# A change to a kernel

A Trainium2 kernel in raw Bass. Each change is traced through the code before it is run; then its result is given, and at the end why.

## The inputs

From the reference program:

~~~python
kernel_name = 'mk_xattn_ffn_d2_seqx_r4_e722a4'
~~~

The reference program's inputs, by name, type and shape:

~~~text
x: float32 [4, 512, 512]
ctx_1024: float32 [4, 512, 256]
fside_BxSx2_0: float32 [4, 512, 2]
L0_xattn_Wq: float32 [128, 256]
L0_xattn_bq: float32 [128]
L0_xattn_Wk: float32 [128, 256]
L0_xattn_bk: float32 [128]
L0_ffn_router_weight: float32 [512]
L0_ffn_router_bias: float32 [1]
L0_ffn_w1: float32 [512, 2048]
L0_ffn_b1: float32 [2048]
L0_ffn_w2: float32 [2048, 512]
L0_ffn_b2: float32 [512]
L1_xattn_Wq: float32 [512, 512]
L1_xattn_Wkv: float32 [256, 1024]
L1_xattn_Wout: float32 [512, 512]
L1_xattn_bout: float32 [512]
L1_ffn_weight: float32 [512, 512]
L1_ffn_bias: float32 [512]
~~~

## The kernel

This version passes the check below. Parts that the changes do not touch are left out, as marked.

~~~python
from contextlib import ExitStack
import concourse.bass as bass
import concourse.mybir as mybir
import numpy as np
F32 = mybir.dt.float32
F32R = mybir.dt.float32r
ACT = mybir.ActivationFunctionType
ALU = mybir.AluOpType
AX = mybir.AxisListType
P = 128
B, S, D = 4, 512, 512
C = 256
DQK = 128
DFF = 2048
H, HD = 32, 16
NT = S // P
KF = D // P
KC = C // P
FB = DFF // 512
W = 512
LN_EPS = 1e-5
TERNARY_EPS = 1e-10
ROPE_BASE = 10000.0
HALF = 4
QUADS = H // 4
PAIRS = 2
ROW_MAX = 48
RING = 4
NQ = B * QUADS
A_PER = 18
A_RING = 3
E_BANK = 4
# ... lines 33 to 49 left out
V_NUMBER = {}
# ... lines 51 to 58 left out
V_PER = 18 * C2_BODY
def build(nc, t):
    with ExitStack() as ctx:
        def sb(name, shape, dt=F32, stack=ctx):
            return stack.enter_context(nc.sbuf_tensor(name, shape, dt))
        def sem(name):
            return ctx.enter_context(nc.semaphore(name))
        banks = ctx.enter_context(nc.psum_tensor("banks", [P, 8, W], F32))
# ... lines 67 to 72 left out
        router = sb("router", [P, B * NT])
        mv = sb("mv", [P, NT, 2])
        stats = sb("stats", [P, NT, 6])
        rstd = sb("rstd", [P, NT])
        minus_half = sb("minus_half", [P, NT])
        small = sb("small", [P, 4 * NT])
        scl = sb("scl", [P, 4])
        cosd = sb("cosd", [P, B * NT, 2 * HALF, 2])
        sind = sb("sind", [P, B * NT, 2 * HALF, 2])
        ones = cosd[:].rearrange("p t f e -> p (t f e)")[:, 0:P]
        ab = ExitStack()
        x2h = sb("x2h", [P, B, KF, S], F32R, ab)
        x2l = sb("x2l", [P, B, KF, S], F32R, ab)
        ph_a = ExitStack()
        xn1 = sb("xn1", [P, NT, D], F32, ph_a)
        xn2 = sb("xn2", [P, NT, D], F32, ph_a)
        xth = sb("xth", [P, KF, S], F32R, ph_a)
        xtl = sb("xtl", [P, KF, S], F32R, ph_a)
        ct = sb("ct", [P, KC, S], F32, ph_a)
        cth = sb("cth", [P, KC, S], F32R, ph_a)
        ctl = sb("ctl", [P, KC, S], F32R, ph_a)
        qh, ql, kh, kl = (sb(n, [P, S], F32R, ph_a) for n in ("qh", "ql", "kh", "kl"))
        att = sb("att", [P, NT, S], F32, ph_a)
        atth = sb("atth", [P, NT, S], F32R, ph_a)
        attl = sb("attl", [P, NT, S], F32R, ph_a)
        wqk = sb("wqk", [P, 2, KC, DQK], F32, ph_a)
        wqkh = sb("wqkh", [P, 2, KC, DQK], F32R, ph_a)
        wqkl = sb("wqkl", [P, 2, KC, DQK], F32R, ph_a)
        bqk = sb("bqk", [P, 2], F32, ph_a)
        rw = sb("rw_sb", [P, D], F32, ph_a)
        b2 = sb("b2_sb", [P, D], F32, ph_a)
        pos = sb("pos_sb", [P, B * NT, 2], F32, ph_a)
        ang = sb("ang", [P, 2, B * NT, 2, HALF], F32, ph_a)
        turns = sb("turns", [P, 2 * B * NT * 2 * HALF], F32, ph_a)
        nmax = sb("nmax", [P, NT], F32, ph_a)
        rsum = sb("rsum", [P, NT], F32, ph_a)
        scratch = sb("scratch", [P, D], F32, ph_a)
        ph_a.close()
        ph_b = ExitStack()
        even = [sb(n, [P, KF, 512], F32R, ph_b) for n in ("w1h0", "w1l0", "w2h0", "w2l0")]
        odd = [sb(n, [P, KF, 512], F32R, ph_b) for n in ("w1h1", "w1l1", "w2h1", "w2l1")]
        w1h, w1l, w2h, w2l = zip(even, odd)
        wst = sb("wst", [P, 4, 2, 512], F32, ph_b)
        g = sb("g", [P, 4, S], F32, ph_b)
        gh = sb("gh", [P, 4, S], F32R, ph_b)
        gl = sb("gl", [P, 4, S], F32R, ph_b)
# ... lines 119 to 130 left out
        tok = sb("tok", [P, NT, D], F32, ph_c1)
# ... lines 132 to 164 left out
        ftok = sb("ftok", [P, NT, D])
        fth = sb("fth", [P, KF, S], F32R)
        ftl = sb("ftl", [P, KF, S], F32R)
        ld_const, ld_x, ld_ct = sem("ld_const"), sem("ld_x"), sem("ld_ct")
        tab, tab_sin = sem("tab"), sem("tab_sin")
        wqk_hi, wqk_lo = sem("wqk_hi"), sem("wqk_lo")
        ln_stats, ln_agg, ln_eps, ln_rstd, ln_xn = (sem("ln_" + n) for n in ("stats", "agg", "eps", "rstd", "xn"))
        ct_hi, ct_lo = sem("ct_hi"), sem("ct_lo")
        a_ready, a_free, a_hi = sem("a_ready"), sem("a_free"), sem("a_hi")
        e_ready, e_max, e_exp, e_rec, e_att = (sem("e_" + n) for n in ("ready", "max", "exp", "rec", "att"))
        rt_z, rt_exp, rt_den, rt_w, x_res, x_b2 = (sem(n) for n in ("rt_z", "rt_exp", "rt_den", "rt_w", "x_res", "x_b2"))
# ... lines 176 to 188 left out
        cw_ld, cw_hi, cw_lo, ld_cb = sem("cw_ld"), sem("cw_hi"), sem("cw_lo"), sem("ld_cb")
        tn_sum, tn_all, tn_scale, tn_done = (sem("tn_" + n) for n in ("sum", "all", "scale", "done"))
        at_copy, o_ready, o_free, o_hi = sem("at_copy"), sem("o_ready"), sem("o_free"), sem("o_hi")
        bo_done = sem("bo_done")
        x_bias, st_out = sem("x_bias"), sem("st_out")
        block = ctx.enter_context(nc.Block())
        def f32(ap):
            return ap.bitcast(F32)
        def r32(ap):
            return ap.bitcast(F32R)
        STARTED = tuple((s, 1) for s in (f1_gelu, f2_free, g_lo, g_hi, q_ready, rope_done, dt_lo, ln_xn)) + (
            (q_free, 4), (v_copied, 4))
        N_CONST = 10
        def wait_apart(eng, sem_, value):
            value = eng.to_reg(value)
            eng.wait_ge(ld_const, 16 * N_CONST)
            eng.wait_ge(sem_, value)
        def three(ah, al, bh, bl):
            return ((ah, bh), (ah, bl), (al, bh))
        A_HEAD = 10
        HI_HEAD, HI_PER = 10, 14
        def a_first(j):
            return A_HEAD + A_PER * j
        def hi_first(j):
            return HI_HEAD + HI_PER * j
        def a_slot(n0, n):
            return (n if isinstance(n0, int) and n0 == 0 else A_HEAD + n) % A_RING
        def o_first(b):
            return 16 * b - 8
        def tile_of(b, i):
            return x[:, bass.ds(NT * b + i, 1), :].rearrange("p o n -> p (o n)")
        @block.sync
        def _(sp):
# ... lines 222 to 231 left out
                sp.dma_start(ct[:], t["ctx"][b].rearrange("(k p) n -> p k n", p=P)).then_inc(ld_ct, 16)
                sp.dma_start(x[:, NT * b:NT * (b + 1), :], t["x"][b].rearrange("(i p) d -> p i d", p=P)).then_inc(ld_x, 16)
                sp.wait_ge(ld_x, 16 * (b + 1))
            sp.wait_ge(x_b2, NT * B)
            sp.wait_ge(a_ready, a_first(B - 1) + 8)
            def wait_slot(n):
                if n >= 4:
                    sp.wait_ge(w_hi, 2 * (n - 3))
                    sp.wait_ge(w_lo, 2 * (n - 3))
# ... lines 241 to 291 left out
        def _(pe):
            def transposes(dst_bank, src, rows=P):
                for i in range(NT):
                    last = pe.transpose(dst_bank[0:rows, i * P:(i + 1) * P], src(i), ident[:])
                return last
            def product(dst, terms):
                for n, (a_, b_) in enumerate(terms):
                    last = pe.matmul(dst, a_, b_, start=(n == 0), stop=(n == len(terms) - 1))
                return last
# ... lines 301 to 303 left out
            def a_bank(n0, n):
                first = n0 + n - A_RING + 1
                if not isinstance(first, int) or first > 0:
                    pe.wait_ge(a_free, first)
                return bank[a_slot(n0, n)]
            def qk_energy(b, n0, n):
                pe.wait_ge(ct_hi, b + 1)
                pe.wait_ge(ct_lo, b + 1)
                for j in range(2):
                    product(a_bank(n0, n + j), [m for k in range(KC) for m in three(
                        wqkh[:, j, k, :], wqkl[:, j, k, :], cth[:, k, :], ctl[:, k, :])]).then_inc(a_ready, 1)
                pe.wait_ge(a_free, n0 + n + 2)
                for i in range(NT):
                    rows = slice(i * P, (i + 1) * P)
                    if not isinstance(b, int):
                        pe.wait_ge(e_exp, NT * b)
                    product(bank[E_BANK + i], three(qh[:, rows], ql[:, rows], kh[:], kl[:])).then_inc(e_ready, 1)
            def transposed(src, ready, value, n0, n):
                pe.wait_ge(ready, value)
                for k in range(KF):
                    transposes(a_bank(n0, n + k), lambda i: src[:, i, k * P:(k + 1) * P]).then_inc(a_ready, 1)
            def ln_att(n0):
                pe.wait_ge(a_free, n0)
                for i in range(NT):
                    rows = slice(i * P, (i + 1) * P)
                    product(a_bank(n0, i), [m for k in range(NT) for m in three(
                        xth[:, k, rows], xtl[:, k, rows], atth[:, k, :], attl[:, k, :])]).then_inc(a_ready, 1)
            qk_energy(0, 0, 0)
            transposed(xn1, ln_xn, 1 + NT, 0, 2)
            transposed(att, e_att, NT, 0, 6)
            with pe.Fori(0, B - 1) as j:
                n0 = a_first(j)
                ln_att(n0)
                qk_energy(j + 1, n0, 4)
                transposed(xn1, ln_xn, 1 + NT * (2 * j + 2), n0, 6)
                transposed(xn2, ln_xn, 1 + NT * (2 * j + 3), n0, 10)
                transposed(att, e_att, NT * (j + 2), n0, 14)
            n0 = a_first(B - 1)
            ln_att(n0)
            transposed(xn2, ln_xn, 1 + NT * 2 * B, n0, 4)
            pe.wait_ge(a_free, a_first(B - 1) + 8)
            pe.wait_ge(e_exp, NT * B)
# ... lines 346 to 485 left out
            def feed_forward(freed):
                pe.wait_ge(o_free, freed)
                for i in range(NT):
                    rows = slice(i * P, (i + 1) * P)
                    product(bank[4 + i], [m for k in range(KF) for m in (
                        (fth[:, k, rows], tern[:, k, :]), (ftl[:, k, rows], tern[:, k, :]))]).then_inc(o_ready, 1)
# ... lines 492 to 503 left out
            feed_forward(16 * B - 4)
        @block.scalar
        def _(act):
            act.wait_ge(ld_const, 16 * N_CONST)
            act.activation(wqkh[:], wqk[:], ACT.Copy).then_inc(wqk_hi, 1)
            def split_ct(b):
                act.wait_ge(ld_ct, 16 * (b + 1))
                act.activation(cth[:], ct[:], ACT.Copy).then_inc(ct_hi, 1)
            def a_group(n0, n):
                act.wait_ge(a_ready, n0 + n + 1)
                return bank[a_slot(n0, n)]
            def softmax(b, n0, n):
                for j, dst in enumerate((qh, kh)):
                    act.activation(dst[:], a_group(n0, n + j), ACT.Identity, bias=bqk[:, j:j + 1]).then_inc(a_hi, 1)
                for i in range(NT):
                    act.wait_ge(e_max, NT * b + i + 1)
                    act.activation(att[:, i, :], bank[E_BANK + i], ACT.Exp, bias=nmax[:, i:i + 1],
                                   accum_out=rsum[:, i:i + 1]).then_inc(e_exp, 1)
            def hi_parts(dst, n0, n):
                for k in range(KF):
                    act.activation(dst(k), a_group(n0, n + k), ACT.Copy).then_inc(a_hi, 1)
            def router_exp(b):
                act.wait_ge(rt_z, NT * (b + 1))
                act.activation(small[:, NT:2 * NT], small[:, 0:NT], ACT.Exp, scale=-1.0,
                               bias=minus_rb[:, 0:1]).then_inc(rt_exp, 1)
            split_ct(0)
            softmax(0, 0, 0)
            hi_parts(lambda k: xth[:, k, :], 0, 2)
            hi_parts(lambda k: atth[:, k, :], 0, 6)
            with act.Fori(0, B - 1) as j:
                n0 = a_first(j)
                act.wait_ge(e_ready, NT * (j + 1))
                split_ct(j + 1)
                softmax(j + 1, n0, 4)
                hi_parts(lambda k: xth[:, k, :], n0, 6)
                hi_parts(lambda k: x2h[:, bass.ds(j, 1), k, :].rearrange("p o n -> p (o n)"), n0, 10)
                hi_parts(lambda k: atth[:, k, :], n0, 14)
                router_exp(j)
            hi_parts(lambda k: x2h[:, B - 1, k, :], a_first(B - 1), 4)
            router_exp(B - 1)
            act.wait_ge(tab, 8)
            for n, dst in ((0, cosd), (1, sind)):
                a_ = ang[:, n].rearrange("p t a f -> p t (a f)")
                act.activation(dst[:, :, :, 0], a_, ACT.Sin, scale=1.0 if n == 0 else -1.0).then_inc(tab_sin, 1)
                act.activation(dst[:, :, :, 1], a_, ACT.Sin).then_inc(tab_sin, 1)
            act.wait_ge(a_free, a_first(B - 1) + 8)
            act.wait_ge(x_b2, NT * B)
            act.wait_ge(tab_sin, 4)
            for fb in range(FB):
                with act.Fori(0, B) as b:
                    it = b + fb * B
# ... lines 555 to 561 left out
            def split_dt(b):
                act.wait_ge(dt_ld, 16 * (b + 1))
                act.activation(dth[:], dt_[:], ACT.Copy).then_inc(dt_hi, 1)
            def c1_batch(b, more):
                for k in range(KF):
                    act.wait_ge(q_ready, 1 + 16 * b + 4 + k + 1)
                    act.activation(yth[:, k, :], bank[4 + k], ACT.Copy).then_inc(q_hi, 1)
                for i in range(NT):
                    act.wait_ge(q_ready, 1 + 16 * b + 8 + i + 1)
                    act.activation(vr[:, bass.ds(QUADS * b, QUADS), i, :],
                                   bank[i].rearrange("p (q n) -> p q n", q=QUADS), ACT.Copy).then_inc(v_copied, 1)
                if more:
                    split_dt(b + 1)
            split_dt(0)
            with act.Fori(0, B - 1) as b:
                c1_batch(b, True)
            c1_batch(B - 1, False)
            def event(it, kind, q, n):
# ... lines 580 to 614 left out
            def copy_att(b):
                act.activation(atok[:].rearrange("p i (q n) -> p i q n", q=QUADS),
                               qr[:, bass.ds(QUADS * b, QUADS), :, :].rearrange("p q i n -> p i q n"),
                               ACT.Copy).then_inc(at_copy, 1)
            def hi_o(dst, n0, first_bank):
                for k in range(KF):
                    act.wait_ge(o_ready, n0 + k + 1)
                    act.activation(dst[:, k, :], bank[first_bank + k], ACT.Copy).then_inc(o_hi, 1)
            act.wait_ge(v_free, len(V_NUMBER))
            copy_att(0)
            hi_o(ath, 0, 0)
            copy_att(1)
            with act.Fori(1, B - 1) as b:
                hi_o(ath, o_first(b), 0)
                hi_o(fth, o_first(b) + 4, 4)
                copy_att(b + 1)
            hi_o(ath, o_first(B - 1), 0)
            hi_o(fth, o_first(B - 1) + 4, 4)
            hi_o(fth, 16 * B - 8, 4)
        @block.vector
        def _(dve):
            def ln_statistics(n, b):
                for i in range(NT):
                    dve.bn_stats(stats[:, i, :], tile_of(b, i)).then_inc(ln_stats, 1)
                for i in range(NT):
                    if isinstance(n, int):
                        dve.wait_ge(ln_stats, NT * n + i + 1)
                    else:
                        wait_apart(dve, ln_stats, NT * n + i + 1)
                    dve.bn_aggr(mv[:, i, :], stats[:, i, :]).then_inc(ln_agg, 1)
            def ln_apply(n, b, dst):
                dve.wait_ge(ln_rstd, n + 1)
                for i in range(NT):
                    dve.tensor_scalar(dst[:, i, :], tile_of(b, i), mv[:, i, 0:1], rstd[:, i:i + 1],
                                      ALU.subtract, ALU.mult).then_inc(ln_xn, 1)
            def a_bank(n0, n):
                return bank[a_slot(n0, n)]
            def low_parts(dst, dst_hi, n0, n, h0, h):
                for k in range(KF):
                    dve.wait_ge(a_hi, h0 + h + k + 1)
                    dve.tensor_tensor(dst(k), a_bank(n0, n + k), f32(dst_hi(k)), ALU.subtract).then_inc(a_free, 1)
            def low_qk(n0, n, h0, h):
                for j, (dst, dst_hi) in enumerate(((ql, qh), (kl, kh))):
                    dve.wait_ge(a_hi, h0 + h + j + 1)
                    dve.scalar_tensor_tensor(dst[:], a_bank(n0, n + j), bqk[:, j:j + 1], f32(dst_hi[:]),
                                             ALU.add, ALU.subtract).then_inc(a_free, 1)
            def maxima(b):
                for i in range(NT):
                    dve.wait_ge(e_ready, NT * b + i + 1)
                    dve.tensor_reduce(nmax[:, i:i + 1], bank[E_BANK + i], AX.X, ALU.max, negate=True).then_inc(e_max, 1)
            def normalise(b):
                for i in range(NT):
                    dve.wait_ge(e_exp, NT * b + i + 1)
                    dve.reciprocal(small[:, 12 + i:13 + i], rsum[:, i:i + 1]).then_inc(e_rec, 1)
                for i in range(NT):
                    dve.wait_ge(e_rec, NT * b + i + 1)
                    dve.tensor_scalar(att[:, i, :], att[:, i, :], small[:, 12 + i:13 + i], None, ALU.mult).then_inc(e_att, 1)
            def add_att(b, n0):
                for i in range(NT):
                    dve.wait_ge(a_ready, n0 + i + 1)
                    dve.tensor_tensor(tile_of(b, i), a_bank(n0, i), tile_of(b, i), ALU.add).then_inc(a_free, 1)
                if isinstance(b, int):
                    dve.wait_ge(a_free, n0 + NT)
                else:
                    wait_apart(dve, a_free, n0 + NT)
            def router_scores(b):
                dve.wait_ge(ln_xn, 1 + NT * (2 * b + 3) if not isinstance(b, int) else 1 + NT * 2 * B)
                for i in range(NT):
                    if i:
                        dve.wait_ge(rt_z, NT * b + i)
                    dve.tensor_tensor_reduce(scratch[:], xn2[:, i, :], rw[:], 1.0, 0.0, ALU.mult, ALU.add,
                                             small[:, i:i + 1]).then_inc(rt_z, 1)
            def router_weight(b):
                dve.wait_ge(rt_exp, b + 1)
                dve.tensor_scalar(small[:, 2 * NT:3 * NT], small[:, NT:2 * NT], 1.0, None, ALU.add).then_inc(rt_den, 1)
                dve.wait_ge(rt_den, b + 1)
                dve.reciprocal(router[:, bass.ds(NT * b, NT)], small[:, 2 * NT:3 * NT]).then_inc(rt_w, 1)
                dve.wait_ge(rt_w, b + 1)
                for i in range(NT):
                    dve.wait_ge(x_res, NT * b + i + 1)
                    dve.scalar_tensor_tensor(tile_of(b, i), b2[:], router[:, bass.ds(NT * b + i, 1)], tile_of(b, i),
                                             ALU.mult, ALU.add).then_inc(x_b2, 1)
            dve.wait_ge(ld_const, 16 * N_CONST)
            dve.tensor_scalar(minus_rb[:], rb[:], -1.0, None, ALU.mult)
            dve.wait_ge(ld_x, 16)
            ln_statistics(0, 0)
            ln_apply(0, 0, xn1)
            low_qk(0, 0, 0, 0)
            maxima(0)
            low_parts(lambda k: xtl[:, k, :], lambda k: xth[:, k, :], 0, 2, 0, 2)
            normalise(0)
            low_parts(lambda k: attl[:, k, :], lambda k: atth[:, k, :], 0, 6, 0, 6)
            with dve.Fori(0, B - 1) as j:
                n0, h0 = a_first(j), hi_first(j)
                wait_apart(dve, ld_x, 16 * (j + 2))
                ln_statistics(2 * j + 1, j + 1)
                ln_apply(2 * j + 1, j + 1, xn1)
                add_att(j, n0)
                ln_statistics(2 * j + 2, j)
                low_qk(n0, 4, h0, 0)
                ln_apply(2 * j + 2, j, xn2)
                maxima(j + 1)
                low_parts(lambda k: xtl[:, k, :], lambda k: xth[:, k, :], n0, 6, h0, 2)
                router_scores(j)
                normalise(j + 1)
                x2_j = lambda m: (lambda k: m[:, bass.ds(j, 1), k, :].rearrange("p o n -> p (o n)"))
                low_parts(x2_j(x2l), x2_j(x2h), n0, 10, h0, 6)
                low_parts(lambda k: attl[:, k, :], lambda k: atth[:, k, :], n0, 14, h0, 10)
                router_weight(j)
            last = B - 1
            n0, h0 = a_first(last), hi_first(last)
            add_att(last, n0)
            ln_statistics(2 * B - 1, last)
            ln_apply(2 * B - 1, last, xn2)
            router_scores(last)
            low_parts(lambda k: x2l[:, last, k, :], lambda k: x2h[:, last, k, :], n0, 4, h0, 0)
            router_weight(last)
            two_pi = 2 * np.pi
            c1 = 6.28125
            c2 = float(np.round((two_pi - c1) * 2.0 ** 20)) / 2.0 ** 20
# ... lines 735 to 749 left out
                dve.scalar_tensor_tensor(both, turns[:], -c, both, ALU.mult, ALU.add).then_inc(tab, 1)
            dve.wait_ge(tab, 7)
            dve.tensor_scalar(both, both, 3.1415925, -3.1415925, ALU.min, ALU.max).then_inc(tab, 1)
            dve.wait_ge(x_b2, NT * B)
            dve.wait_ge(tab_sin, 4)
            dve.wait_ge(a_ready, a_first(B - 1) + 8)
            def split_hi(fb, c):
                dve.wait_ge(w_ld, 32 * (4 * fb + c + 1))
                for j, dst in enumerate((w1h, w2h)):
                    dve.tensor_copy(dst[fb % 2][:, bass.ds(c, 1), :], wst[:, bass.ds(c, 1), j, :]).then_inc(w_hi, 1)
            for c in range(4):
                split_hi(0, c)
            for fb in range(FB):
                with dve.Fori(0, B) as b:
                    it = b + fb * B
                    for f in range(4):
                        dve.wait_ge(f1_gelu, 1 + 4 * it + f + 1)
                        dve.tensor_copy(gh[:, f, :], g[:, f, :]).then_inc(g_hi, 1)
                    if fb:
                        dve.wait_ge(f2_ready, 4 * B * fb)
                    split_hi(fb + 1, b)
                    for i in range(NT):
                        dve.wait_ge(f2_ready, 4 * it + i + 1)
                        dve.scalar_tensor_tensor(tile_of(b, i), bank[4 + i], router[:, bass.ds(NT * b + i, 1)],
                                                 tile_of(b, i), ALU.mult, ALU.add).then_inc(f2_free, 1)
            dve.wait_ge(f2_free, 1 + 4 * B * FB)
            dve.wait_ge(w_lo, 8 * (FB + 1))
            ln_statistics(2 * B, 0)
            ln_apply(2 * B, 0, tok)
            def rotate(b, c0, bank0, dst, slot0):
                for i in range(NT):
                    n = slot0 + i
# ... lines 782 to 795 left out
            def c1_batch(b, more):
                rotate(b, 0, 0, kr, 0)
                for k in range(KF):
                    dve.wait_ge(q_hi, KF * b + k + 1)
                    dve.tensor_tensor(ytl[:, k, :], bank[4 + k], f32(yth[:, k, :]), ALU.subtract).then_inc(q_free, 1)
                if more:
                    ln_statistics(2 * B + 1 + b, b + 1)
                    ln_apply(2 * B + 1 + b, b + 1, tok)
                rotate(b, 12, 4, qr, NT)
            with dve.Fori(0, B - 1) as b:
                c1_batch(b, True)
# ... lines 807 to 878 left out
            def normed(b, n):
                if isinstance(b, int):
                    dve.wait_ge(o_free, n)
                else:
                    wait_apart(dve, o_free, n)
                ln_statistics(3 * B + b, b)
                ln_apply(3 * B + b, b, ftok)
            def add_ff(b, n):
                for i in range(NT):
                    dve.wait_ge(x_bias, NT * b + i + 1)
# ... lines 889 to 904 left out
        def _(pool):
            def rstd_of(n):
                if isinstance(n, int):
                    pool.wait_ge(ln_agg, NT * (n + 1))
                    pool.wait_ge(ln_xn, 1 + NT * n)
                else:
                    wait_apart(pool, ln_agg, NT * (n + 1))
                    wait_apart(pool, ln_xn, 1 + NT * n)
                pool.tensor_scalar(rstd[:], mv[:, :, 1], LN_EPS, 1.0, ALU.add, ALU.mult).then_inc(ln_eps, 1)
                pool.wait_ge(ln_eps, n + 1)
                pool.tensor_tensor(rstd[:], rstd[:], minus_half[:], ALU.pow).then_inc(ln_rstd, 1)
            pool.wait_ge(ld_const, 16 * N_CONST)
            pool.wait_ge(wqk_hi, 1)
            pool.tensor_tensor(wqkl[:], wqk[:], f32(wqkh[:]), ALU.subtract).then_inc(wqk_lo, 1)
            def split_ct(b):
                pool.wait_ge(ct_hi, b + 1)
                pool.tensor_tensor(ctl[:], ct[:], f32(cth[:]), ALU.subtract).then_inc(ct_lo, 1)
            def residual(b, n):
                for i in range(NT):
                    if isinstance(b, int):
                        pool.wait_ge(ln_xn, 1 + NT * n + i + 1)
                    else:
                        wait_apart(pool, ln_xn, 1 + NT * n + i + 1)
                    pool.tensor_tensor(tile_of(b, i), tile_of(b, i), xn2[:, i, :], ALU.add).then_inc(x_res, 1)
            split_ct(0)
            rstd_of(0)
            with pool.Fori(0, B - 1) as j:
                rstd_of(2 * j + 1)
                split_ct(j + 1)
                rstd_of(2 * j + 2)
                residual(j, 2 * j + 2)
            rstd_of(2 * B - 1)
            residual(B - 1, 2 * B - 1)
            pool.wait_ge(a_ready, a_first(B - 1) + 8)
            pool.wait_ge(tab_sin, 4)
            def split_lo(fb, c):
                if isinstance(c, int):
                    pool.wait_ge(w_hi, 2 * (4 * fb + c + 1))
                else:
                    wait_apart(pool, w_hi, 2 * (4 * fb + c + 1))
                for j, (dst, hi_) in enumerate(((w1l, w1h), (w2l, w2h))):
                    pool.tensor_tensor(dst[fb % 2][:, bass.ds(c, 1), :], wst[:, bass.ds(c, 1), j, :],
                                       f32(hi_[fb % 2][:, bass.ds(c, 1), :]), ALU.subtract).then_inc(w_lo, 1)
            for c in range(4):
                split_lo(0, c)
            for fb in range(FB):
                with pool.Fori(0, B) as b:
                    it = b + fb * B
                    for f in range(4):
# ... lines 954 to 968 left out
            def split_dt(b):
                pool.wait_ge(dt_hi, b + 1)
                pool.tensor_tensor(dtl[:], dt_[:], f32(dth[:]), ALU.subtract).then_inc(dt_lo, 1)
            def c1_batch(b, more):
                add_rotated(b, 0, kr, 0)
                if more:
                    rstd_of(2 * B + 1 + b)
                    split_dt(b + 1)
                add_rotated(b, 8, qr, NT)
# ... lines 978 to 1077 left out
def kernel(**inputs):
# ... lines 1079 to 1082 left out
    t = {k: nc.dram_tensor("in_" + k, a.shape, mybir.dt.from_np(a.dtype), kind="ExternalInput").ap() for k, a in arrays.items()}
    t["out"] = nc.dram_tensor("out", (B, S, D), F32, kind="ExternalOutput").ap()
# ... lines 1085 to 1088 left out
~~~

## The check

Each version is built for the chip and then run in the instruction-level simulator with its race detector on. The run must end, and the outputs must be finite and agree with the reference within bounds. A version can fail by a data race, a semaphore race, a deadlock, NaN or inf, wrong values, a read of memory that it has not written, or a refusal by the build. The simulator fills memory that was never written with NaN and refuses most reads of bytes that still belong to an earlier tile.

## Change 1, to the kernel above

~~~diff
--- before.py
+++ after.py
@@ -75,7 +75,8 @@
         stats = sb("stats", [P, NT, 6])
         rstd = sb("rstd", [P, NT])
         minus_half = sb("minus_half", [P, NT])
-        small = sb("small", [P, 4 * NT])
+        shift = sb("shift", [P, NT])
+        small = sb("small", [P, 5 * NT])
         scl = sb("scl", [P, 4])
         cosd = sb("cosd", [P, B * NT, 2 * HALF, 2])
         sind = sb("sind", [P, B * NT, 2 * HALF, 2])
@@ -84,35 +85,37 @@
         x2h = sb("x2h", [P, B, KF, S], F32R, ab)
         x2l = sb("x2l", [P, B, KF, S], F32R, ab)
         ph_a = ExitStack()
-        xn1 = sb("xn1", [P, NT, D], F32, ph_a)
-        xn2 = sb("xn2", [P, NT, D], F32, ph_a)
-        xth = sb("xth", [P, KF, S], F32R, ph_a)
-        xtl = sb("xtl", [P, KF, S], F32R, ph_a)
         ct = sb("ct", [P, KC, S], F32, ph_a)
         cth = sb("cth", [P, KC, S], F32R, ph_a)
         ctl = sb("ctl", [P, KC, S], F32R, ph_a)
         qh, ql, kh, kl = (sb(n, [P, S], F32R, ph_a) for n in ("qh", "ql", "kh", "kl"))
-        att = sb("att", [P, NT, S], F32, ph_a)
-        atth = sb("atth", [P, NT, S], F32R, ph_a)
-        attl = sb("attl", [P, NT, S], F32R, ph_a)
         wqk = sb("wqk", [P, 2, KC, DQK], F32, ph_a)
         wqkh = sb("wqkh", [P, 2, KC, DQK], F32R, ph_a)
         wqkl = sb("wqkl", [P, 2, KC, DQK], F32R, ph_a)
-        bqk = sb("bqk", [P, 2], F32, ph_a)
+        att = sb("att", [P, NT, S], F32, ph_a)
+        xn1 = sb("xn1", [P, NT, D], F32, ph_a)
+        sb("phase_a_pad", [P, 3, D], F32, ph_a)
+        xn2 = sb("xn2", [P, NT, D], F32, ph_a)
+        b2w = sb("b2w", [P, 2, D], F32, ph_a)
         rw = sb("rw_sb", [P, D], F32, ph_a)
         b2 = sb("b2_sb", [P, D], F32, ph_a)
+        scratch = sb("scratch", [P, D], F32, ph_a)
+        bqk = sb("bqk", [P, 2], F32, ph_a)
         pos = sb("pos_sb", [P, B * NT, 2], F32, ph_a)
         ang = sb("ang", [P, 2, B * NT, 2, HALF], F32, ph_a)
         turns = sb("turns", [P, 2 * B * NT * 2 * HALF], F32, ph_a)
         nmax = sb("nmax", [P, NT], F32, ph_a)
         rsum = sb("rsum", [P, NT], F32, ph_a)
-        scratch = sb("scratch", [P, D], F32, ph_a)
+        xth = sb("xth", [P, KF, S], F32R, ph_a)
+        xtl = sb("xtl", [P, KF, S], F32R, ph_a)
+        atth = sb("atth", [P, NT, S], F32R, ph_a)
+        attl = sb("attl", [P, NT, S], F32R, ph_a)
         ph_a.close()
         ph_b = ExitStack()
         even = [sb(n, [P, KF, 512], F32R, ph_b) for n in ("w1h0", "w1l0", "w2h0", "w2l0")]
+        wst = sb("wst", [P, 4, 2, 512], F32, ph_b)
         odd = [sb(n, [P, KF, 512], F32R, ph_b) for n in ("w1h1", "w1l1", "w2h1", "w2l1")]
         w1h, w1l, w2h, w2l = zip(even, odd)
-        wst = sb("wst", [P, 4, 2, 512], F32, ph_b)
         g = sb("g", [P, 4, S], F32, ph_b)
         gh = sb("gh", [P, 4, S], F32R, ph_b)
         gl = sb("gl", [P, 4, S], F32R, ph_b)
@@ -168,7 +171,8 @@
         ld_const, ld_x, ld_ct = sem("ld_const"), sem("ld_x"), sem("ld_ct")
         tab, tab_sin = sem("tab"), sem("tab_sin")
         wqk_hi, wqk_lo = sem("wqk_hi"), sem("wqk_lo")
-        ln_stats, ln_agg, ln_eps, ln_rstd, ln_xn = (sem("ln_" + n) for n in ("stats", "agg", "eps", "rstd", "xn"))
+        ln_stats, ln_agg, ln_eps, ln_pow, ln_rstd, ln_xn = (
+            sem("ln_" + n) for n in ("stats", "agg", "eps", "pow", "rstd", "xn"))
         ct_hi, ct_lo = sem("ct_hi"), sem("ct_lo")
         a_ready, a_free, a_hi = sem("a_ready"), sem("a_free"), sem("a_hi")
         e_ready, e_max, e_exp, e_rec, e_att = (sem("e_" + n) for n in ("ready", "max", "exp", "rec", "att"))
@@ -189,6 +193,7 @@
         cw_ld, cw_hi, cw_lo, ld_cb = sem("cw_ld"), sem("cw_hi"), sem("cw_lo"), sem("ld_cb")
         tn_sum, tn_all, tn_scale, tn_done = (sem("tn_" + n) for n in ("sum", "all", "scale", "done"))
         at_copy, o_ready, o_free, o_hi = sem("at_copy"), sem("o_ready"), sem("o_free"), sem("o_hi")
+        b2_w = sem("b2_w")
         bo_done = sem("bo_done")
         x_bias, st_out = sem("x_bias"), sem("st_out")
         block = ctx.enter_context(nc.Block())
@@ -232,8 +237,7 @@
                 sp.dma_start(ct[:], t["ctx"][b].rearrange("(k p) n -> p k n", p=P)).then_inc(ld_ct, 16)
                 sp.dma_start(x[:, NT * b:NT * (b + 1), :], t["x"][b].rearrange("(i p) d -> p i d", p=P)).then_inc(ld_x, 16)
                 sp.wait_ge(ld_x, 16 * (b + 1))
-            sp.wait_ge(x_b2, NT * B)
-            sp.wait_ge(a_ready, a_first(B - 1) + 8)
+            sp.wait_ge(a_free, a_first(B - 1))
             def wait_slot(n):
                 if n >= 4:
                     sp.wait_ge(w_hi, 2 * (n - 3))
@@ -306,40 +310,48 @@
                 if not isinstance(first, int) or first > 0:
                     pe.wait_ge(a_free, first)
                 return bank[a_slot(n0, n)]
-            def qk_energy(b, n0, n):
+            def queries_keys(b, n0, n):
                 pe.wait_ge(ct_hi, b + 1)
                 pe.wait_ge(ct_lo, b + 1)
                 for j in range(2):
                     product(a_bank(n0, n + j), [m for k in range(KC) for m in three(
                         wqkh[:, j, k, :], wqkl[:, j, k, :], cth[:, k, :], ctl[:, k, :])]).then_inc(a_ready, 1)
+            def energies(b, n0, n):
                 pe.wait_ge(a_free, n0 + n + 2)
                 for i in range(NT):
                     rows = slice(i * P, (i + 1) * P)
-                    if not isinstance(b, int):
+                    if not isinstance(b, int) or b:
                         pe.wait_ge(e_exp, NT * b)
                     product(bank[E_BANK + i], three(qh[:, rows], ql[:, rows], kh[:], kl[:])).then_inc(e_ready, 1)
             def transposed(src, ready, value, n0, n):
                 pe.wait_ge(ready, value)
                 for k in range(KF):
                     transposes(a_bank(n0, n + k), lambda i: src[:, i, k * P:(k + 1) * P]).then_inc(a_ready, 1)
-            def ln_att(n0):
-                pe.wait_ge(a_free, n0)
-                for i in range(NT):
+            def ln_att(n0, n, tiles):
+                for i in tiles:
                     rows = slice(i * P, (i + 1) * P)
-                    product(a_bank(n0, i), [m for k in range(NT) for m in three(
+                    product(a_bank(n0, n + i), [m for k in range(NT) for m in three(
                         xth[:, k, rows], xtl[:, k, rows], atth[:, k, :], attl[:, k, :])]).then_inc(a_ready, 1)
-            qk_energy(0, 0, 0)
+            def a_iteration(j):
+                n0 = a_first(j)
+                queries_keys(j + 1, n0, 0)
+                ln_att(n0, 2, (0, 1))
+                energies(j + 1, n0, 0)
+                ln_att(n0, 2, (2, 3))
+                transposed(xn1, ln_xn, 1 + NT * (2 * j + 2), n0, 6)
+                transposed(att, e_att, NT * (j + 2), n0, 10)
+                transposed(xn2, ln_xn, 1 + NT * (2 * j + 3), n0, 14)
+            queries_keys(0, 0, 0)
+            energies(0, 0, 0)
             transposed(xn1, ln_xn, 1 + NT, 0, 2)
             transposed(att, e_att, NT, 0, 6)
-            with pe.Fori(0, B - 1) as j:
-                n0 = a_first(j)
-                ln_att(n0)
-                qk_energy(j + 1, n0, 4)
-                transposed(xn1, ln_xn, 1 + NT * (2 * j + 2), n0, 6)
-                transposed(xn2, ln_xn, 1 + NT * (2 * j + 3), n0, 10)
-                transposed(att, e_att, NT * (j + 2), n0, 14)
+            pe.wait_ge(a_free, A_HEAD)
+            with pe.Fori(0, B - 2) as j:
+                a_iteration(j)
+            a_iteration(B - 2)
             n0 = a_first(B - 1)
-            ln_att(n0)
+            pe.wait_ge(a_free, n0)
+            ln_att(n0, 0, range(NT))
             transposed(xn2, ln_xn, 1 + NT * 2 * B, n0, 4)
             pe.wait_ge(a_free, a_first(B - 1) + 8)
             pe.wait_ge(e_exp, NT * B)
@@ -504,6 +516,11 @@
             feed_forward(16 * B - 4)
         @block.scalar
         def _(act):
+            def ln_apply(n, b, dst):
+                act.wait_ge(ln_rstd, n + 1)
+                for i in range(NT):
+                    act.activation(dst[:, i, :], tile_of(b, i), ACT.Identity, scale=rstd[:, i:i + 1],
+                                   bias=shift[:, i:i + 1]).then_inc(ln_xn, 1)
             act.wait_ge(ld_const, 16 * N_CONST)
             act.activation(wqkh[:], wqk[:], ACT.Copy).then_inc(wqk_hi, 1)
             def split_ct(b):
@@ -512,13 +529,20 @@
             def a_group(n0, n):
                 act.wait_ge(a_ready, n0 + n + 1)
                 return bank[a_slot(n0, n)]
-            def softmax(b, n0, n):
+            def hi_qk(n0, n):
                 for j, dst in enumerate((qh, kh)):
                     act.activation(dst[:], a_group(n0, n + j), ACT.Identity, bias=bqk[:, j:j + 1]).then_inc(a_hi, 1)
+            def exps(b):
                 for i in range(NT):
                     act.wait_ge(e_max, NT * b + i + 1)
                     act.activation(att[:, i, :], bank[E_BANK + i], ACT.Exp, bias=nmax[:, i:i + 1],
                                    accum_out=rsum[:, i:i + 1]).then_inc(e_exp, 1)
+            def normalise(b):
+                for i in range(NT):
+                    act.wait_ge(e_rec, NT * b + i + 1)
+                    act.activation(att[:, i, :], att[:, i, :], ACT.Copy, scale=small[:, 12 + i:13 + i]).then_inc(e_att, 1)
+            def hi_x2(b, n0, n):
+                hi_parts(lambda k: x2h[:, bass.ds(b, 1), k, :].rearrange("p o n -> p (o n)"), n0, n)
             def hi_parts(dst, n0, n):
                 for k in range(KF):
                     act.activation(dst(k), a_group(n0, n + k), ACT.Copy).then_inc(a_hi, 1)
@@ -526,29 +550,39 @@
                 act.wait_ge(rt_z, NT * (b + 1))
                 act.activation(small[:, NT:2 * NT], small[:, 0:NT], ACT.Exp, scale=-1.0,
                                bias=minus_rb[:, 0:1]).then_inc(rt_exp, 1)
-            split_ct(0)
-            softmax(0, 0, 0)
-            hi_parts(lambda k: xth[:, k, :], 0, 2)
-            hi_parts(lambda k: atth[:, k, :], 0, 6)
-            with act.Fori(0, B - 1) as j:
-                n0 = a_first(j)
-                act.wait_ge(e_ready, NT * (j + 1))
-                split_ct(j + 1)
-                softmax(j + 1, n0, 4)
-                hi_parts(lambda k: xth[:, k, :], n0, 6)
-                hi_parts(lambda k: x2h[:, bass.ds(j, 1), k, :].rearrange("p o n -> p (o n)"), n0, 10)
-                hi_parts(lambda k: atth[:, k, :], n0, 14)
-                router_exp(j)
-            hi_parts(lambda k: x2h[:, B - 1, k, :], a_first(B - 1), 4)
-            router_exp(B - 1)
             act.wait_ge(tab, 8)
             for n, dst in ((0, cosd), (1, sind)):
                 a_ = ang[:, n].rearrange("p t a f -> p t (a f)")
                 act.activation(dst[:, :, :, 0], a_, ACT.Sin, scale=1.0 if n == 0 else -1.0).then_inc(tab_sin, 1)
                 act.activation(dst[:, :, :, 1], a_, ACT.Sin).then_inc(tab_sin, 1)
+            split_ct(0)
+            ln_apply(0, 0, xn1)
+            hi_qk(0, 0)
+            exps(0)
+            hi_parts(lambda k: xth[:, k, :], 0, 2)
+            normalise(0)
+            split_ct(1)
+            hi_parts(lambda k: atth[:, k, :], 0, 6)
+            def a_iteration(j, more):
+                n0 = a_first(j)
+                hi_qk(n0, 0)
+                ln_apply(2 * j + 1, j + 1, xn1)
+                if more:
+                    split_ct(j + 2)
+                exps(j + 1)
+                normalise(j + 1)
+                hi_parts(lambda k: xth[:, k, :], n0, 6)
+                ln_apply(2 * j + 2, j, xn2)
+                hi_parts(lambda k: atth[:, k, :], n0, 10)
+                hi_x2(j, n0, 14)
+                router_exp(j)
+            with act.Fori(0, B - 2) as j:
+                a_iteration(j, True)
+            a_iteration(B - 2, False)
+            ln_apply(2 * B - 1, B - 1, xn2)
+            hi_x2(B - 1, a_first(B - 1), 4)
+            router_exp(B - 1)
             act.wait_ge(a_free, a_first(B - 1) + 8)
-            act.wait_ge(x_b2, NT * B)
-            act.wait_ge(tab_sin, 4)
             for fb in range(FB):
                 with act.Fori(0, B) as b:
                     it = b + fb * B
@@ -572,7 +606,9 @@
                                    bank[i].rearrange("p (q n) -> p q n", q=QUADS), ACT.Copy).then_inc(v_copied, 1)
                 if more:
                     split_dt(b + 1)
+                    ln_apply(2 * B + 1 + b, b + 1, tok)
             split_dt(0)
+            ln_apply(2 * B, 0, tok)
             with act.Fori(0, B - 1) as b:
                 c1_batch(b, True)
             c1_batch(B - 1, False)
@@ -624,12 +660,15 @@
             copy_att(0)
             hi_o(ath, 0, 0)
             copy_att(1)
+            ln_apply(3 * B, 0, ftok)
             with act.Fori(1, B - 1) as b:
                 hi_o(ath, o_first(b), 0)
                 hi_o(fth, o_first(b) + 4, 4)
                 copy_att(b + 1)
+                ln_apply(3 * B + b, b, ftok)
             hi_o(ath, o_first(B - 1), 0)
             hi_o(fth, o_first(B - 1) + 4, 4)
+            ln_apply(4 * B - 1, B - 1, ftok)
             hi_o(fth, 16 * B - 8, 4)
         @block.vector
         def _(dve):
@@ -638,15 +677,14 @@
                     dve.bn_stats(stats[:, i, :], tile_of(b, i)).then_inc(ln_stats, 1)
                 for i in range(NT):
                     if isinstance(n, int):
+                        if n and i == 0:
+                            dve.wait_ge(ln_rstd, n)
                         dve.wait_ge(ln_stats, NT * n + i + 1)
                     else:
+                        if i == 0:
+                            wait_apart(dve, ln_rstd, n)
                         wait_apart(dve, ln_stats, NT * n + i + 1)
                     dve.bn_aggr(mv[:, i, :], stats[:, i, :]).then_inc(ln_agg, 1)
-            def ln_apply(n, b, dst):
-                dve.wait_ge(ln_rstd, n + 1)
-                for i in range(NT):
-                    dve.tensor_scalar(dst[:, i, :], tile_of(b, i), mv[:, i, 0:1], rstd[:, i:i + 1],
-                                      ALU.subtract, ALU.mult).then_inc(ln_xn, 1)
             def a_bank(n0, n):
                 return bank[a_slot(n0, n)]
             def low_parts(dst, dst_hi, n0, n, h0, h):
@@ -662,23 +700,21 @@
                 for i in range(NT):
                     dve.wait_ge(e_ready, NT * b + i + 1)
                     dve.tensor_reduce(nmax[:, i:i + 1], bank[E_BANK + i], AX.X, ALU.max, negate=True).then_inc(e_max, 1)
-            def normalise(b):
+            def reciprocals(b):
                 for i in range(NT):
                     dve.wait_ge(e_exp, NT * b + i + 1)
                     dve.reciprocal(small[:, 12 + i:13 + i], rsum[:, i:i + 1]).then_inc(e_rec, 1)
-                for i in range(NT):
-                    dve.wait_ge(e_rec, NT * b + i + 1)
-                    dve.tensor_scalar(att[:, i, :], att[:, i, :], small[:, 12 + i:13 + i], None, ALU.mult).then_inc(e_att, 1)
-            def add_att(b, n0):
-                for i in range(NT):
-                    dve.wait_ge(a_ready, n0 + i + 1)
-                    dve.tensor_tensor(tile_of(b, i), a_bank(n0, i), tile_of(b, i), ALU.add).then_inc(a_free, 1)
-                if isinstance(b, int):
-                    dve.wait_ge(a_free, n0 + NT)
+            def add_att(b, n0, n, tiles):
+                for i in tiles:
+                    dve.wait_ge(a_ready, n0 + n + i + 1)
+                    dve.tensor_tensor(tile_of(b, i), a_bank(n0, n + i), tile_of(b, i), ALU.add).then_inc(a_free, 1)
+            def x_added(n):
+                if isinstance(n, int):
+                    dve.wait_ge(a_free, n)
                 else:
-                    wait_apart(dve, a_free, n0 + NT)
+                    wait_apart(dve, a_free, n)
             def router_scores(b):
-                dve.wait_ge(ln_xn, 1 + NT * (2 * b + 3) if not isinstance(b, int) else 1 + NT * 2 * B)
+                dve.wait_ge(ln_xn, 1 + NT * ((2 * B if isinstance(b, int) and b == B - 1 else 2 * b + 3)))
                 for i in range(NT):
                     if i:
                         dve.wait_ge(rt_z, NT * b + i)
@@ -688,47 +724,10 @@
                 dve.wait_ge(rt_exp, b + 1)
                 dve.tensor_scalar(small[:, 2 * NT:3 * NT], small[:, NT:2 * NT], 1.0, None, ALU.add).then_inc(rt_den, 1)
                 dve.wait_ge(rt_den, b + 1)
-                dve.reciprocal(router[:, bass.ds(NT * b, NT)], small[:, 2 * NT:3 * NT]).then_inc(rt_w, 1)
-                dve.wait_ge(rt_w, b + 1)
-                for i in range(NT):
-                    dve.wait_ge(x_res, NT * b + i + 1)
-                    dve.scalar_tensor_tensor(tile_of(b, i), b2[:], router[:, bass.ds(NT * b + i, 1)], tile_of(b, i),
-                                             ALU.mult, ALU.add).then_inc(x_b2, 1)
+                dve.reciprocal(router[:, bass.ds(NT * b, NT)], small[:, 2 * NT:3 * NT])
+                dve.reciprocal(small[:, 4 * NT:5 * NT], small[:, 2 * NT:3 * NT]).then_inc(rt_w, 1)
             dve.wait_ge(ld_const, 16 * N_CONST)
             dve.tensor_scalar(minus_rb[:], rb[:], -1.0, None, ALU.mult)
-            dve.wait_ge(ld_x, 16)
-            ln_statistics(0, 0)
-            ln_apply(0, 0, xn1)
-            low_qk(0, 0, 0, 0)
-            maxima(0)
-            low_parts(lambda k: xtl[:, k, :], lambda k: xth[:, k, :], 0, 2, 0, 2)
-            normalise(0)
-            low_parts(lambda k: attl[:, k, :], lambda k: atth[:, k, :], 0, 6, 0, 6)
-            with dve.Fori(0, B - 1) as j:
-                n0, h0 = a_first(j), hi_first(j)
-                wait_apart(dve, ld_x, 16 * (j + 2))
-                ln_statistics(2 * j + 1, j + 1)
-                ln_apply(2 * j + 1, j + 1, xn1)
-                add_att(j, n0)
-                ln_statistics(2 * j + 2, j)
-                low_qk(n0, 4, h0, 0)
-                ln_apply(2 * j + 2, j, xn2)
-                maxima(j + 1)
-                low_parts(lambda k: xtl[:, k, :], lambda k: xth[:, k, :], n0, 6, h0, 2)
-                router_scores(j)
-                normalise(j + 1)
-                x2_j = lambda m: (lambda k: m[:, bass.ds(j, 1), k, :].rearrange("p o n -> p (o n)"))
-                low_parts(x2_j(x2l), x2_j(x2h), n0, 10, h0, 6)
-                low_parts(lambda k: attl[:, k, :], lambda k: atth[:, k, :], n0, 14, h0, 10)
-                router_weight(j)
-            last = B - 1
-            n0, h0 = a_first(last), hi_first(last)
-            add_att(last, n0)
-            ln_statistics(2 * B - 1, last)
-            ln_apply(2 * B - 1, last, xn2)
-            router_scores(last)
-            low_parts(lambda k: x2l[:, last, k, :], lambda k: x2h[:, last, k, :], n0, 4, h0, 0)
-            router_weight(last)
             two_pi = 2 * np.pi
             c1 = 6.28125
             c2 = float(np.round((two_pi - c1) * 2.0 ** 20)) / 2.0 ** 20
@@ -750,15 +749,50 @@
                 dve.scalar_tensor_tensor(both, turns[:], -c, both, ALU.mult, ALU.add).then_inc(tab, 1)
             dve.wait_ge(tab, 7)
             dve.tensor_scalar(both, both, 3.1415925, -3.1415925, ALU.min, ALU.max).then_inc(tab, 1)
-            dve.wait_ge(x_b2, NT * B)
-            dve.wait_ge(tab_sin, 4)
-            dve.wait_ge(a_ready, a_first(B - 1) + 8)
             def split_hi(fb, c):
                 dve.wait_ge(w_ld, 32 * (4 * fb + c + 1))
                 for j, dst in enumerate((w1h, w2h)):
                     dve.tensor_copy(dst[fb % 2][:, bass.ds(c, 1), :], wst[:, bass.ds(c, 1), j, :]).then_inc(w_hi, 1)
+            dve.wait_ge(ld_x, 16)
+            ln_statistics(0, 0)
+            low_qk(0, 0, 0, 0)
+            maxima(0)
+            reciprocals(0)
+            low_parts(lambda k: xtl[:, k, :], lambda k: xth[:, k, :], 0, 2, 0, 2)
+            low_parts(lambda k: attl[:, k, :], lambda k: atth[:, k, :], 0, 6, 0, 6)
+            def a_iteration(j):
+                n0, h0 = a_first(j), hi_first(j)
+                low_qk(n0, 0, h0, 0)
+                if isinstance(j, int):
+                    dve.wait_ge(ld_x, 16 * (j + 2))
+                else:
+                    wait_apart(dve, ld_x, 16 * (j + 2))
+                ln_statistics(2 * j + 1, j + 1)
+                add_att(j, n0, 2, (0, 1))
+                maxima(j + 1)
+                reciprocals(j + 1)
+                add_att(j, n0, 2, (2, 3))
+                x_added(n0 + 6)
+                ln_statistics(2 * j + 2, j)
+                low_parts(lambda k: xtl[:, k, :], lambda k: xth[:, k, :], n0, 6, h0, 2)
+                low_parts(lambda k: attl[:, k, :], lambda k: atth[:, k, :], n0, 10, h0, 6)
+                router_scores(j)
+                x2_j = lambda m: (lambda k: m[:, bass.ds(j, 1), k, :].rearrange("p o n -> p (o n)"))
+                low_parts(x2_j(x2l), x2_j(x2h), n0, 14, h0, 10)
+                router_weight(j)
+            with dve.Fori(0, B - 2) as j:
+                a_iteration(j)
+            a_iteration(B - 2)
+            last = B - 1
+            n0, h0 = a_first(last), hi_first(last)
+            add_att(last, n0, 0, range(NT))
+            x_added(n0 + NT)
+            ln_statistics(2 * B - 1, last)
             for c in range(4):
                 split_hi(0, c)
+            router_scores(last)
+            low_parts(lambda k: x2l[:, last, k, :], lambda k: x2h[:, last, k, :], n0, 4, h0, 0)
+            router_weight(last)
             for fb in range(FB):
                 with dve.Fori(0, B) as b:
                     it = b + fb * B
@@ -767,6 +801,8 @@
                         dve.tensor_copy(gh[:, f, :], g[:, f, :]).then_inc(g_hi, 1)
                     if fb:
                         dve.wait_ge(f2_ready, 4 * B * fb)
+                    else:
+                        dve.wait_ge(x_b2, NT * B)
                     split_hi(fb + 1, b)
                     for i in range(NT):
                         dve.wait_ge(f2_ready, 4 * it + i + 1)
@@ -775,7 +811,6 @@
             dve.wait_ge(f2_free, 1 + 4 * B * FB)
             dve.wait_ge(w_lo, 8 * (FB + 1))
             ln_statistics(2 * B, 0)
-            ln_apply(2 * B, 0, tok)
             def rotate(b, c0, bank0, dst, slot0):
                 for i in range(NT):
                     n = slot0 + i
@@ -800,7 +835,6 @@
                     dve.tensor_tensor(ytl[:, k, :], bank[4 + k], f32(yth[:, k, :]), ALU.subtract).then_inc(q_free, 1)
                 if more:
                     ln_statistics(2 * B + 1 + b, b + 1)
-                    ln_apply(2 * B + 1 + b, b + 1, tok)
                 rotate(b, 12, 4, qr, NT)
             with dve.Fori(0, B - 1) as b:
                 c1_batch(b, True)
@@ -882,7 +916,6 @@
                 else:
                     wait_apart(dve, o_free, n)
                 ln_statistics(3 * B + b, b)
-                ln_apply(3 * B + b, b, ftok)
             def add_ff(b, n):
                 for i in range(NT):
                     dve.wait_ge(x_bias, NT * b + i + 1)
@@ -910,9 +943,12 @@
                 else:
                     wait_apart(pool, ln_agg, NT * (n + 1))
                     wait_apart(pool, ln_xn, 1 + NT * n)
+                pool.tensor_scalar(shift[:], mv[:, :, 0], -1.0, 0.0, ALU.mult, ALU.add)
                 pool.tensor_scalar(rstd[:], mv[:, :, 1], LN_EPS, 1.0, ALU.add, ALU.mult).then_inc(ln_eps, 1)
                 pool.wait_ge(ln_eps, n + 1)
-                pool.tensor_tensor(rstd[:], rstd[:], minus_half[:], ALU.pow).then_inc(ln_rstd, 1)
+                pool.tensor_tensor(rstd[:], rstd[:], minus_half[:], ALU.pow).then_inc(ln_pow, 1)
+                pool.wait_ge(ln_pow, n + 1)
+                pool.tensor_tensor(shift[:], shift[:], rstd[:], ALU.mult).then_inc(ln_rstd, 1)
             pool.wait_ge(ld_const, 16 * N_CONST)
             pool.wait_ge(wqk_hi, 1)
             pool.tensor_tensor(wqkl[:], wqk[:], f32(wqkh[:]), ALU.subtract).then_inc(wqk_lo, 1)
@@ -926,17 +962,35 @@
                     else:
                         wait_apart(pool, ln_xn, 1 + NT * n + i + 1)
                     pool.tensor_tensor(tile_of(b, i), tile_of(b, i), xn2[:, i, :], ALU.add).then_inc(x_res, 1)
+            def add_b2(b):
+                for i in range(NT):
+                    if i == 0:
+                        wait_apart(pool, rt_w, b + 1)
+                    if isinstance(b, int):
+                        pool.wait_ge(x_res, NT * b + i + 1)
+                    else:
+                        wait_apart(pool, x_res, NT * b + i + 1)
+                    pool.tensor_scalar(b2w[:, i % 2, :], b2[:], small[:, 4 * NT + i:4 * NT + i + 1], 0.0,
+                                       ALU.mult, ALU.add).then_inc(b2_w, 1)
+                    if isinstance(b, int):
+                        pool.wait_ge(b2_w, NT * b + i + 1)
+                    else:
+                        wait_apart(pool, b2_w, NT * b + i + 1)
+                    pool.tensor_tensor(tile_of(b, i), tile_of(b, i), b2w[:, i % 2, :], ALU.add).then_inc(x_b2, 1)
             split_ct(0)
             rstd_of(0)
-            with pool.Fori(0, B - 1) as j:
+            split_ct(1)
+            def a_iteration(j, more):
                 rstd_of(2 * j + 1)
-                split_ct(j + 1)
+                if more:
+                    split_ct(j + 2)
                 rstd_of(2 * j + 2)
                 residual(j, 2 * j + 2)
+                add_b2(j)
+            with pool.Fori(0, B - 2) as j:
+                a_iteration(j, True)
+            a_iteration(B - 2, False)
             rstd_of(2 * B - 1)
-            residual(B - 1, 2 * B - 1)
-            pool.wait_ge(a_ready, a_first(B - 1) + 8)
-            pool.wait_ge(tab_sin, 4)
             def split_lo(fb, c):
                 if isinstance(c, int):
                     pool.wait_ge(w_hi, 2 * (4 * fb + c + 1))
@@ -947,6 +1001,8 @@
                                        f32(hi_[fb % 2][:, bass.ds(c, 1), :]), ALU.subtract).then_inc(w_lo, 1)
             for c in range(4):
                 split_lo(0, c)
+            residual(B - 1, 2 * B - 1)
+            add_b2(B - 1)
             for fb in range(FB):
                 with pool.Fori(0, B) as b:
                     it = b + fb * B
~~~

### Trace

1. Hunks in order.
   - `shift` is added and `small` grows to 5*NT. The phase A buffers are reordered, with `phase_a_pad` and `b2w` new; `wst` moves between `even` and `odd`.
   - Semaphores `ln_pow` and `b2_w` are added.
   - SP waits `a_free >= a_first(B-1)` before weights.
   - PE: new ring order, with the last trip peeled off.
   - ACT takes over `ln_apply` and `normalise`; the Sin tables move to the front.
   - DVE: `bn_aggr` waits on `ln_rstd`, `split_hi(0, c)` moves up, `ln_apply` goes.
   - Pool computes `shift` and takes over the b2 addition.

2. Ring numbering. Per trip PE fills n = 0,1 (q,k), 2,3, then 4,5 (`ln_att`), 6-9 (xn1), 10-13 (att), 14-17 (xn2). DVE frees `low_qk` 0,1, `add_att` 2,3 and 4,5, then 6, 10, 14: the same order, 18 in all. Slots are (10+n)%3, and 18 is a multiple of 3, so trips join. The head ends at index 9, slot 0; index 10 takes slot 1. ACT's `a_hi` counts are 2+4+4+4 = 14 = `HI_PER`, with offsets 0, 2, 6, 10 matching DVE's. In the tail n0 = 64 and h0 = 52; both agree.

3. Does `ln_att` start before xtl and attl are complete? Its first bank, n = 2, waits `a_free >= n0`. For j = 0 that is 10, all of the head; for j = 1 it is 28; for the peeled j = 2 it is 46. All low parts are finished. Overwriting xth needs `a_ready >= n0+7`, after all four `ln_att` products. Closed.

4. Softmax buffers. `energies` waits `a_free >= n0+2`, both low halves, and `e_exp >= NT*b` for the old E banks. `exps(j+1)` overwrites att after ACT itself waited for the preceding att transposes. `normalise` waits `e_rec`, which follows `e_exp`. For `small[12:16]`, the next reciprocals wait for an `e_exp` that ACT issues after the old `normalise`, and the Trainium skill's PSUM page calls ScalarE's queue strict FIFO. `nmax` and `rsum` are held by `e_exp` and `e_rec`. Closed.

5. LayerNorm handoff. Pool waits `ln_agg` 4(n+1) and `ln_xn` 1+4n, so ACT has finished with the old `rstd` and `shift`. The first `shift` write has no increment of its own, but the next Pool instruction's `ln_eps` wait precedes its use, and each core works on its own partitions in order. `bn_aggr` n waits `ln_rstd >= n`, after Pool's last read of `mv`. The initial 1 on `ln_xn` cannot be confused with ACT's increments: Pool needs it before `ln_rstd` 1, which ACT needs.

6. Does ACT overwrite xn1 or xn2 too early? xn1: ACT's own xth copies waited for its transposes. xn2 has three readers. PE is covered by `hi_x2`, DVE by `router_exp` waiting on `rt_z`, and Pool's residual precedes the next `rstd_of` in Pool's queue. x[j+1] is loaded before statistics, and `ln_rstd` carries that on to ACT. Covered.

7. Could the b2 path stall or race? `add_b2(j)` waits `rt_w >= j+1`; DVE gives it at the end of trip j, needing `rt_exp` from ACT's end of trip j. Neither needs anything Pool does after `add_b2(j)`, as `split_ct(j+2)` and `rstd_of(2j+2)` come earlier. `small[16:20]` lies within 20 columns; its next writer follows a `router_scores` wait that needs a later Pool `rstd_of`. `b2w` has two slots, and Pool's `b2_w` wait for the tile in between comes before each reuse. `x_res` and `b2_w` order each x tile. `wait_apart` with an int passes a constant to `to_reg`; nothing printed rejects that.

8. Trips for deadlock, j = 0: PE needs `ct_lo` 2, given by `split_ct(1)` before the loop. ACT's `split_ct(2)` follows `hi_qk`, so cth is no longer read, and `ln_apply(1)` needs `rstd_of(1)`, which Pool issues first. j = 1 uses `split_ct(3)`; j = 2 has none left. The SP lines around the ct load are partly omitted. No cycle is visible.

9. Aliasing, in KiB from the phase start.
   - A: ct/cth/ctl 0-12, q/k 12-20, wqk group 20-26, att 26-34, xn1 34-42, pad 42-48, xn2 48-56, b2w 56-60, rw/b2/scratch 60-66, small ones to about 68.2, xth, xtl, atth, attl to about 98.2.
   - B: even weights 0-32, wst 32-48, odd 48-80, g 80-88, gh, gl to 104.
   - SP's `a_free >= 64` covers every att and xn1 transpose, so wst is clear.
   - `split_hi(0, c)` overwrites ct, cth, kh, kl, wqk and wqkh, whose last users precede `maxima(B-1)`. Pool's `w1l0`/`w2l0` hit ctl, qh, ql, wqkl and att, all dead by then.

10. Are the odd weights early? `split_hi(1, b)` lands on xn2 and scratch to xth, and at fb = 0 DVE first waits `x_b2 >= 16`, after Pool's residual and b2 additions. Pool's odd low halves cover b2w, rw, b2, xth and xtl and follow `w_hi`. ACT's g overlaps xtl/atth, guarded by `a_free >= 72`. That `x_b2` wait also protects x and `router` for the FFN update. Pool's order `split_lo(0)`, `residual`, `add_b2` does not touch xn2 or b2 early.

11. The removed `tab_sin` waits: Sin now runs on ACT right after the `wqkh` copy, after `tab` 8, and every later ACT increment that DVE or Pool waits for follows it in FIFO order. Part of the table code and `rotate` are omitted.

12. Later norms. tok is rewritten after ACT's yth copies, which wait on q_ready 16b+9; `ln_apply(2B)` follows DVE's `f2_free` and `w_lo` waits through `ln_rstd`. In C1 Pool's `rstd_of` precedes `split_dt`, while ACT does `split_dt` first; ACT's side only needs the load, so no cycle. ftok is rewritten after `hi_o(fth)` read the earlier transposes; norm numbers 12, 13, 14, 15 follow on from 11. `add_bias` and the `normed` callers are omitted.

13. Operands: Identity with [P,1] scale and bias, Copy with a [P,1] scale, and Pool operands all in SBUF. ACTIVATE takes per-partition pointers, per the Trainium skill's ScalarE page. Applying x*rstd - mean*rstd changes rounding only. Persistent growth is tens of bytes; phase A stays under phase B's 104 KiB.

14. No fault was found. The riskiest new access is `split_hi(1, b)` over xn2 while Pool could still be reading it; `dve.wait_ge(x_b2, NT * B)` closes it. The remaining doubt sits in omitted lines and in `to_reg` on an int. The forecast is a pass.

Verdict before the run: it passes the check (chance of passing: 82 in 100).

### Result

The version passed the check.

## Why change 1 passed

A near version deadlocked:

~~~text
DeadlockException: Deadlock detected!
simulate(): machine quiescent with 36 timeline(s) still parked — deadlock:
  core 0 I-3369: parked on SemWait { wait: SyncWait { sync_type: semaphore, id: 115, ant_name: Some("a_ready"), wait_mode: sem_ge_imm, wait_value: Some(64), wait_reg: None }, receive_overhead_ns: 8 }
  core 0 I-4650: parked on SemWait { wait: SyncWait { sync_type: semaphore, id: 112, ant_name: Some("ln_xn"), wait_mode: sem_ge_imm, wait_value: Some(33), wait_reg: None }, receive_overhead_ns: 7 }
[cut]
~~~

From that version to this one:

~~~diff
--- before.py
+++ after.py
@@ -715,5 +715,5 @@
                     wait_apart(dve, a_free, n)
             def router_scores(b):
-                dve.wait_ge(ln_xn, 1 + NT * (2 * b + 3) if not isinstance(b, int) else 1 + NT * 2 * B)
+                dve.wait_ge(ln_xn, 1 + NT * ((2 * B if isinstance(b, int) and b == B - 1 else 2 * b + 3)))
                 for i in range(NT):
                     if i:
~~~

The weakest place was the peeled trip `a_iteration(B - 2)`, which runs DVE code with an integer `j = 2`. In it `router_scores(2)` must wait for norm 6. `ln_xn` starts at 1 and gains 4 per norm, so seven applies (0 to 6) give 29. The line `2 * B if isinstance(b, int) and b == B - 1 else 2 * b + 3` yields 1 + 4*7 = 29 there, and 1 + 4*8 = 33 only for b = 3.

The near version took every integer `b` as the last batch, so the peeled trip asked for 33. That needs `ln_apply(7)`, whose statistics DVE itself issues later, after `add_att(last, ...)`. DVE thus waits on its own later work. This matches the message: `ln_xn` at 33 is likely DVE. `a_ready` at 64 is likely ACT in `hi_x2` for the last xn2 bank (46 + 17 + 1). PE needs `a_free` 61 to fill that bank, while DVE stopped at 60, before the x2 `low_parts`.

The deciding rule comes from the code: a wait is satisfiable only if its increments do not depend on what follows it. The message confirms the two values.

On a chip. No chip run of this version is shown, and a pass in the simulator leaves that open.

The trace in hindsight. No step tested the wait that decides the near version. Step 8 ("No cycle is visible") checked the context splits and `ln_apply(1)`, and step 7 argued that the b2 path cannot stall, but neither computed the threshold of `router_scores` in the peeled trip: 29, reached after norm 6. The pass therefore rested on an unchecked count.

Step 9 is false in "attl to about 98.2": 68.2 plus four buffers of 8 KiB is about 100.2. Step 13's bound of 104 KiB still holds.

Steps 8, 11 and 12 lean partly on omitted lines. The pass settles, for the simulator, those doubts and step 7's about `to_reg` with an integer.

To carry over. When a loop's last trip is peeled, recompute every helper that branches on `isinstance(b, int)`, since an integer no longer means the final batch; check each wait value against the increments available before it.
